# A change to a kernel

A Trainium2 kernel in raw Bass. Each change is traced through the code before it is run; then its result is given, and at the end why.

## The inputs

The reference program's inputs, by name, type and shape:

~~~text
x: float32 [32, 32, 512]
itok_B_0_23: int32 [32]
itok_B_0_2: int32 [32]
L0_cond_W: float32 [512, 512]
L0_cond_b: float32 [512]
L0_cond_lora_As: float32 [32, 512, 16]
L0_cond_lora_Bs: float32 [32, 16, 512]
L0_attn_Wq: float32 [512, 512]
L0_attn_Wk: float32 [512, 128]
L0_attn_Wv: float32 [512, 128]
L0_attn_Wo: float32 [512, 512]
L0_attn_cos: float32 [512, 16]
L0_attn_sin: float32 [512, 16]
L0_cond2_W: float32 [512, 512]
L0_cond2_lora_A: float32 [5, 512, 32]
L0_cond2_lora_B_w: float32 [512, 32]
L0_ffn_router_w: float32 [4, 512]
L0_ffn_A: float32 [4, 16, 512]
L0_ffn_B: float32 [4, 512, 16]
~~~

## The kernel

This version passes the check below. Parts that the changes do not touch are left out, as marked.

~~~python
from contextlib import ExitStack
import numpy as np
import concourse.bass as bass
from concourse import mybir
F32 = mybir.dt.float32
F32R = mybir.dt.float32r
I32 = mybir.dt.int32
ALU = mybir.AluOpType
ACT = mybir.ActivationFunctionType
AX = mybir.AxisListType
P = 128
B, T, D = 32, 32, 512
KT = D // P
G = 4
SEQ = B // G
TOK = SEQ * T
TT = TOK // P
HD, NG, PH = 16, 8, 4
R1, R2 = 16, 32
SLOTS, LABELS = 32, 5
E, R = 4, 16
EW = E * R + E
PAIRS = SEQ // 2
NEG = -3.0e38
STEPS = 9
POOL_SLOTS = 4
C_ID, C_SEL, C_CAUSAL, C_KG, C_SLOT, C_LABEL, C_TRI, C_SIGN, C_N = 0, 128, 384, 416, 420, 428, 432, 464, 465
M_CS, M_BIAS, M_SMALL = 0, 2 * T, 2 * T + KT
M_N = M_SMALL + C_N - C_CAUSAL
W_RAT, W_BW, W_A2T, W_BT, W_N = 0, KT * EW, KT * EW + KT * P, KT * EW + KT * P + 2 * D, KT * EW + KT * P + 3 * D
def rope_rows():
    p = np.arange(P)
    return HD * (NG // 2 * (p // 64) + p % 32 // 8) + 8 * (p // 32 % 2) + p % 8
def shape_constants():
    c = np.zeros((P, C_N), np.float32)
    p = np.arange(P)
    c[:, C_ID:C_ID + P] = np.eye(P)
    c[:, C_SIGN] = np.where(rope_rows() % HD < HD // 2, -1, 1)
    c[:, C_CAUSAL:C_CAUSAL + T] = np.where(np.arange(T)[None] <= (p % T)[:, None], 0, NEG)
    c[:, C_KG:C_KG + NG // 2] = (rope_rows() // HD % (NG // 2))[:, None] == np.arange(NG // 2)
    c[:, C_SLOT:C_SLOT + SEQ] = 2.0 * ((p // R1)[:, None] == np.arange(SEQ))
    c[:, C_LABEL:C_LABEL + 4] = 0.5 * ((p // R2)[:, None] == np.arange(4))
    j_before_e = np.arange(E)[None, :] < np.arange(E)[:, None]
    c[:, C_TRI:C_TRI + 2 * E * E] = np.stack([j_before_e, ~j_before_e], 1).reshape(-1)
    for a in range(4):
        for half in range(2):
            for d in range(HD):
                c[HD * (a + 4 * half) + d, C_SEL + 64 * a + 32 * half + HD * (a % 2) + d] = 1
    return c
def program(nc, xt, xn, idt, wt, wq, wkv, wo, w2, mix_in, small_in, lA, lB, consts, out):
    ctx = ExitStack()
    with ctx:
        def sb(name, shape, dt=F32):
            return ctx.enter_context(nc.sbuf_tensor(name, shape, dt))
        def sem(name):
            return ctx.enter_context(nc.semaphore(name))
        K = sb("K", [P, C_CAUSAL])
        mix = sb("mixed", [P, M_N])
        ids = sb("ids", [1, 2, B], I32)
        Wn = sb("Wn", [P, KT, D])
        W2 = Wn
        WT = [sb(f"WT{i}", [P, KT, D], F32R) for i in "hl"]
        Wqn = sb("Wqn", [P, KT, D])
        Wq = [sb(f"Wq{i}", [P, KT, PH, P], F32R) for i in "hl"]
        Wkv = [sb(f"Wkv{i}", [P, KT, 2, P], F32R) for i in "hl"]
        Won = Wqn
        Wo = [sb(f"Wo{i}", [P, PH, D], F32R) for i in "hl"]
        BT = [sb("BTh", [P, D], F32R),
              sb("BTl", [P, D], F32R)]
        RL = sb("RL", [P, LABELS, KT, EW])
        RS = sb("RS", [P, SEQ, KT, EW])
        xF = [sb(f"xF{i}", [P, KT, TOK]) for i in range(2)]
        xT = [sb(f"xT{i}", [P, KT, TOK], F32R) for i in "hl"]
        A1 = [sb(f"A1{i}", [P, SEQ, R1, KT]) for i in range(2)]
        B1 = [sb(f"B1{i}", [P, D]) for i in range(2)]
        hT = sb("hT", [P, TOK])
        yS = [sb(f"yT{i}", [P, KT, TOK], F32R) for i in "hl"]
        qx = sb("qx", [P, PH, TOK])
        kx = sb("kx", [P, TOK])
        kv = sb("kv", [P, 2, TOK])
        qkc = sb("qkc", [P, PH + 1, TOK])
        qks = sb("qks", [P, PH + 1, TOK])
        sin2 = sb("sin2", [P, T])
        qr = sb("qr", [P, SEQ, PH, T])
        kr = sb("kr", [P, TOK])
        Kbd = sb("Kbd", [P, SEQ, NG // 2, T])
        Vbd = sb("Vbd", [P, SEQ, 2, 2 * HD])
        sm = sb("sm", [P, 2, 2 * NG, T])
        C4 = sm[:].rearrange("p i a b -> p (i a b)")[:, 0:4 * EW].rearrange("p (l n) -> p l n", l=4)
        mx = sb("mx", [P, PAIRS, 2 * NG])
        ex = sb("ex", [P, PAIRS, 2 * NG, T])
        su = sb("su", [P, PAIRS, 2 * NG])
        ri = sb("ri", [P, PAIRS, 2 * NG])
        PT = sb("PT", [P, 2, 4, P])
        RTT = PT[0:EW].rearrange("p i s n -> p (i s n)")[:, 0:D]
        cT = [sb(f"cT{i}", [P, PH, SEQ, T], F32R) for i in "hl"]
        xres = sb("xres", [P, TT, D])
        x1 = sb("x1", [P, 2, TT, D])
        early = x1[:].rearrange("p a t d -> p (a t d)")
        RAT = early[:, W_RAT:W_BW].rearrange("p (c n) -> p c n", c=KT)
        Bw4 = early[:, W_BW:W_A2T].rearrange("p (c m) -> p c m", c=KT)
        A2T = early[:, W_A2T:W_BT].rearrange("p (i k m) -> p i k m", i=2, k=KT)
        Btn = RS[:].rearrange("p s k n -> p (s k n)")[:, 0:D]
        x1T = sb("x1T", [P, TT, KT, P])
        Wkvn = x1T[:].rearrange("p t (k n) m -> p (t k) n m", n=2)
        mid = sb("mid", [P, TT, EW])
        m1 = sb("m1", [P, TT])
        lm = sb("lm", [P, TT, E])
        above = sb("above", [P, TT, E, 2, E])
        rk = sb("rk", [P, TT, E])
        le = sb("le", [P, TT, E])
        gw = sb("gw", [P, TT, E])
        gs = sb("gs", [P, TT])
        gr = sb("gr", [P, TT])
        mg = sb("mg", [P, TT, 2, E * R])
        mgT = sb("mgT", [P, TT, P], F32R)
        bank = [ctx.enter_context(nc.psum_tensor(f"bank{i}", [P, 512], F32)) for i in range(8)]
        FR, SMALL, SC, YB, ZB, XB = bank[0:2], bank[2], bank[3:5], bank[5], bank[6], bank[7]
        d_ids, d_K, d_mix, d_kv, d_o, d_w2, d_small, d_bt, d_xres, d_rs, d_slot_pool = map(
            sem, "d_ids d_K d_mix d_kv d_o d_w2 d_small d_bt d_xres d_rs d_slot_pool".split())
        d_W = [sem(f"d_W{k}") for k in range(KT)]
        d_q = [sem(f"d_q{k}") for k in range(2)]
        d_x = [[sem(f"d_x{i}{h}") for h in range(2)] for i in range(2)]
        d_out = [sem(f"d_out{i}") for i in range(2)]
        d_slot = [sem(f"d_slot{i}") for i in range(2)]
        RTT_ps, RTT_sb, C4_ps, C4_sb, RL_ps, RL_sb, BT_h, zeroed, signed = map(
            sem, "RTT_ps RTT_sb C4_ps C4_sb RL_ps RL_sb BT_h zeroed signed".split())
        WT_h, WT_l, Wq_h, Wq_l, Wkv_h, Wkv_l, Wo_h, Wo_l, BT_l, xT_h, xT_l, yT_h, yT_l, cT_l = map(
            sem, "WT_h WT_l Wq_h Wq_l Wkv_h Wkv_l Wo_h Wo_l BT_l xT_h xT_l yT_h yT_l cT_l".split())
        h_ps, h_sb, y_ps, q_ps, q_sb, kv_ps, kv_sb, kx_sb, k_sin, q_sin, k_cos, q_cos = map(
            sem, "h_ps h_sb y_ps q_ps q_sb kv_ps kv_sb kx_sb k_sin q_sin k_cos q_cos".split())
        k_rope, q_rope, kbd_sb, vs_ps, vbd_sb = map(sem, "k_rope q_rope kbd_sb vs_ps vbd_sb".split())
        sc_ps, masked, maxed, shifted, exped, summed, recip, normed, pt_ps, pt_sb, ctx_ps, ctx_sb = map(
            sem, "sc_ps masked maxed shifted exped summed recip normed pt_ps pt_sb ctx_ps ctx_sb".split())
        wo_ps, x1_sb, x1T_ps, x1T_sb, mid_ps, mid_sb = map(
            sem, "wo_ps x1_sb x1T_ps x1T_sb mid_ps mid_sb".split())
        g_step, g_exp, g_mid, mgT_ps, mgT_h, mgT_l, dl_ps, fin_sb = map(
            sem, "g_step g_exp g_mid mgT_ps mgT_h mgT_l dl_ps fin_sb".split())
        ident = K[:, C_ID:C_ID + P]
        COS, SIN = mix[:, M_CS:M_CS + T], mix[:, M_CS + T:M_CS + 2 * T]
        bias = mix[:, M_BIAS:M_BIAS + KT]
        def small(col, n):
            return mix[:, M_SMALL + col - C_CAUSAL:M_SMALL + col - C_CAUSAL + n]
        def flat(ap):
            return ap.rearrange("p a b -> p (a b)")
        def load_slots(eng, g, seqs, arrived):
            slots = [eng.value_load(ids[0:1, 0, g * SEQ + s:g * SEQ + s + 1], min_val=0, max_val=SLOTS - 1) for s in seqs]
            for s, slot in zip(seqs, slots):
                eng.dma_start(A1[g % 2][:, s].rearrange("p r k -> p (r k)"),
                              lA[bass.ds(slot, 1)].rearrange("a p n -> p (a n)")).then_inc(arrived, 16)
                eng.dma_start(B1[g % 2][R1 * s:R1 * (s + 1), :],
                              lB[bass.ds(slot, 1)].rearrange("a r o -> (a r) o")).then_inc(arrived, 16)
        block = ctx.enter_context(nc.Block())
        @block.sync
        def _(sp):
            xf = xn.rearrange("(g t s) u d -> g t (s u) d", g=G, t=TT)
            of = out.rearrange("(g t s) u d -> g t (s u) d", g=G, t=TT)
            def load_x(g):
                if g >= 2:
                    sp.wait_ge(h_ps, g - 1)
                    sp.wait_ge(xT_l, 2 * (g - 1))
                for h in range(2):
                    sp.dma_start(xF[g % 2][:, 2 * h:2 * h + 2], xt[g, :, 2 * h:2 * h + 2]).then_inc(d_x[g % 2][h], 16)
            def load_labels(g):
                if g:
                    sp.wait_ge(mid_ps, TT * g)
                else:
                    sp.wait_ge(RL_sb, KT)
                    sp.wait_ge(BT_l, 1)
                for s in range(SEQ):
                    label = sp.value_load(ids[0:1, 1, g * SEQ + s:g * SEQ + s + 1], min_val=0, max_val=LABELS - 1)
                    sp.dma_start(RS[:, s].rearrange("p k n -> p (k n)"),
                                 RL[:, bass.ds(label, 1)].rearrange("p a k n -> p (a k n)")).then_inc(d_rs, 16)
            def load_xres(g):
                if g:
                    sp.wait_ge(x1_sb, TT * g)
                for t in range(TT):
                    sp.dma_start(xres[:, t, :], xf[g, t]).then_inc(d_xres, 16)
            def next_slots(g):
                if g >= 2:
                    sp.wait_ge(h_ps, g - 1)
                    sp.wait_ge(y_ps, 2 * (g - 1))
                load_slots(sp, g, range(SEQ), d_slot[g % 2])
            def load_w(k):
                sp.dma_start(Wn[:, k], wt[k]).then_inc(d_W[k], 16)
            def load_ids():
                sp.dma_start(ids[:], idt).then_inc(d_ids, 16)
            def load_wq(i):
                sp.dma_start(Wqn[:, 2 * i:2 * i + 2], wq[:, 2 * i:2 * i + 2]).then_inc(d_q[i], 16)
            def load_constants():
                sp.dma_start(K[:], consts[:, 0:C_CAUSAL]).then_inc(d_K, 16)
            def load_mix():
                sp.dma_start(mix[:], mix_in).then_inc(d_mix, 16)
            def first_slots():
                sp.wait_ge(d_ids, 16)
                load_slots(sp, 0, range(POOL_SLOTS, SEQ), d_slot[0])
            def load_wkv():
                sp.dma_start(Wkvn, wkv).then_inc(d_kv, 16)
            def load_w2():
                sp.wait_ge(WT_l, KT)
                sp.dma_start(W2[:], w2).then_inc(d_w2, 16)
            def load_small():
                sp.dma_start(early[:, 0:W_BT], small_in[:, 0:W_BT]).then_inc(d_small, 16)
            def load_wo():
                sp.wait_ge(Wq_l, KT)
                sp.dma_start(Won[:], wo).then_inc(d_o, 16)
            def load_b():
                sp.dma_start(Btn, small_in[:, W_BT:W_N]).then_inc(d_bt, 16)
            def store_tile(g, t):
                sp.wait_ge(fin_sb, TT * g + t + 1)
                sp.dma_start(of[g, t], x1[:, g % 2, t, :]).then_inc(d_out[g % 2], 16)
            load_mix()
            load_ids()
            load_w(3)
            load_x(0)
            first_slots()
            load_small()
            load_w2()
            load_xres(0)
            load_wkv()
            load_x(1)
            load_wo()
            load_x(2)
            load_b()
            load_constants()
            next_slots(1)
            load_x(3)
            next_slots(2)
            next_slots(3)
            load_labels(0)
            load_labels(1)
            load_xres(1)
            store_tile(0, 0)
            load_xres(2)
            store_tile(0, 1)
            load_labels(2)
            store_tile(1, 0)
            load_xres(3)
            store_tile(1, 1)
            load_labels(3)
            store_tile(2, 0)
            store_tile(2, 1)
            store_tile(3, 0)
            store_tile(3, 1)
            for i in range(2):
                sp.wait_ge(d_out[i], 16 * TT * G // 2)
        @block.scalar
        def _(act):
            def load_w(k):
                act.dma_start(Wn[:, k], wt[k]).then_inc(d_W[k], 16)
            def load_wq(i):
                act.dma_start(Wqn[:, 2 * i:2 * i + 2], wq[:, 2 * i:2 * i + 2]).then_inc(d_q[i], 16)
            def copy(dst, src):
                return nc.scalar.copy(dst, src)
            def load_exp():
                act.wait_ge(zeroed, 1)
                nc.scalar.activation(gs[:], gr[:], ACT.Exp)
            def x_high(g, h):
                act.wait_ge(d_x[g % 2][h], 16 * (g // 2 + 1))
                if g:
                    act.wait_ge(y_ps, 2 * g)
                copy(flat(xT[0][:, 2 * h:2 * h + 2]), flat(xF[g % 2][:, 2 * h:2 * h + 2])).then_inc(xT_h, 1)
            def w_high(k):
                act.wait_ge(d_W[k], 16)
                copy(WT[0][:, k], Wn[:, k]).then_inc(WT_h, 1)
            def wq_high(c):
                act.wait_ge(d_q[c // 2], 16)
                copy(flat(Wq[0][:, c]), Wqn[:, c]).then_inc(Wq_h, 1)
            def wo_high(h):
                act.wait_ge(d_o, 16)
                copy(Wo[0][:, h], Won[:, h]).then_inc(Wo_h, 1)
            def y_high(g, h):
                if g == 0:
                    act.wait_ge(d_mix, 16)
                act.wait_ge(y_ps, 2 * g + h + 1)
                for c in (2 * h, 2 * h + 1):
                    nc.scalar.activation(yS[0][:, c, :], FR[h][:, (c % 2) * TOK:(c % 2 + 1) * TOK], ACT.Identity,
                                         bias=bias[:, c:c + 1]).then_inc(yT_h, 1)
            def swap(dst, src):
                for r in range(0, P, 32):
                    i = copy(dst[r:r + 32], src[r ^ 32:(r ^ 32) + 32])
                return i
            def q_swap(g, h):
                act.wait_ge(q_ps, 2 * g + h + 1)
                swap(flat(qx[:, 2 * h:2 * h + 2]), FR[h][:]).then_inc(q_sb, 1)
            def kv_copy(g):
                act.wait_ge(kv_ps, g + 1)
                copy(flat(kv[:]), SMALL[:]).then_inc(kv_sb, 1)
            def k_swap(g):
                swap(kx[:], SMALL[:, 0:TOK]).then_inc(kx_sb, 1)
            def v_copy(g):
                act.wait_ge(vs_ps, g + 1)
                copy(Vbd[:].rearrange("p s h n -> p (s h n)"), SMALL[:]).then_inc(vbd_sb, 1)
            def rtt_copy():
                act.wait_ge(RTT_ps, 1)
                copy(RTT, YB[0:EW]).then_inc(RTT_sb, 1)
            def b_high():
                act.wait_ge(d_bt, 16)
                nc.scalar.mul(BT[0][:], Btn, 4.0).then_inc(BT_h, 1)
            def rl_copy(k, src):
                act.wait_ge(RL_ps, k + 1)
                copy(RL[:, :, k], src[:, 0:LABELS * EW].rearrange("p (l n) -> p l n", l=LABELS)).then_inc(RL_sb, 1)
            def exp(g, j):
                act.wait_ge(shifted, PAIRS * g + j + 1)
                nc.scalar.activation(flat(ex[:, j]), flat(sm[:, j % 2]), ACT.Exp, scale=HD ** -0.5).then_inc(exped, 1)
            def pt_copy(g, j, src):
                act.wait_ge(pt_ps, PAIRS * g + j + 1)
                copy(flat(PT[:, j % 2]), src[:]).then_inc(pt_sb, 1)
            def ctx_high(g, r, src):
                act.wait_ge(ctx_ps, 2 * g + r + 1)
                copy(cT[0][:, :, 4 * r:4 * r + 4, :].rearrange("p h s t -> p s h t"),
                     src[:].rearrange("p (s h t) -> p s h t", s=4, h=PH)).then_inc(ctx_sb, 1)
            def x1_cols(g, t, src):
                act.wait_ge(x1T_ps, TT * g + t + 1)
                copy(flat(x1T[:, t]), src[:]).then_inc(x1T_sb, 1)
            def gate_exp(g, ts, n=0):
                act.wait_ge(g_step, STEPS * (g + n) + 4)
                nc.scalar.activation(flat(le[:, ts]), flat(lm[:, ts]), ACT.Exp).then_inc(g_exp, 1)
            def mgT_copy(g, ts, src):
                act.wait_ge(mgT_ps, TT * g + ts.stop)
                copy(mgT[:, ts], src[:, 2 * P:4 * P].rearrange("p (t n) -> p t n", t=TT)[:, ts]).then_inc(mgT_h, ts.stop - ts.start)
# ... lines 322 to 385 left out
            pt_copy(1, 1, YB)
            gate_exp(0, slice(0, TT))
            q_swap(2, 0)
            kv_copy(2)
            mgT_copy(0, slice(0, TT), XB)
            k_swap(2)
            ctx_high(1, 0, ZB)
# ... lines 393 to 405 left out
            pt_copy(2, 0, ZB)
            gate_exp(1, slice(0, TT))
            exp(2, 3)
            q_swap(3, 0)
            pt_copy(2, 1, YB)
            q_swap(3, 1)
            kv_copy(3)
            mgT_copy(1, slice(0, TT), XB)
            k_swap(3)
            ctx_high(2, 0, ZB)
# ... lines 416 to 420 left out
            exp(3, 1)
            pt_copy(3, 0, FR[0])
            x1_cols(2, 0, XB)
            x1_cols(2, 1, YB)
            exp(3, 2)
            pt_copy(3, 1, FR[1])
            exp(3, 3)
            ctx_high(3, 0, ZB)
            pt_copy(3, 2, FR[0])
            gate_exp(2, slice(0, TT))
            pt_copy(3, 3, FR[1])
            ctx_high(3, 1, SMALL)
            x1_cols(3, 0, SC[0])
            mgT_copy(2, slice(0, TT), XB)
            gate_exp(3, slice(0, 1))
            x1_cols(3, 1, SC[1])
            gate_exp(3, slice(1, 2), 1)
            mgT_copy(3, slice(0, 1), SC[0])
            mgT_copy(3, slice(1, 2), SC[1])
        @block.gpsimd
        def _(pool):
            def norm(g, j):
                pool.wait_ge(recip, PAIRS * g + j + 1)
                nc.gpsimd.tensor_tensor(ex[:, j], ex[:, j],
                                        ri[:, j, :, None].broadcast_to((P, 2 * NG, T)), ALU.mult).then_inc(normed, 1)
            def shift(g, j):
                pool.wait_ge(maxed, PAIRS * g + j + 1)
                nc.gpsimd.tensor_tensor(sm[:, j % 2], sm[:, j % 2], mx[:, j, :, None].broadcast_to((P, 2 * NG, T)),
                                        ALU.subtract).then_inc(shifted, 1)
            def k_times_cos(g):
                if g == 0:
                    pool.wait_ge(d_mix, 16)
                pool.wait_ge(kv_sb, g + 1)
                nc.gpsimd.tensor_tensor(qkc[:, PH].rearrange("p (s t) -> p s t", t=T), kv[:, 0].rearrange("p (s t) -> p s t", t=T),
                                        COS[:, None, :].broadcast_to((P, SEQ, T)), ALU.mult).then_inc(k_cos, 1)
            def k_times_sin(g):
                if g == 0:
                    pool.wait_ge(signed, 1)
                pool.wait_ge(kx_sb, g + 1)
                nc.gpsimd.tensor_tensor(qks[:, PH].rearrange("p (s t) -> p s t", t=T), kx[:].rearrange("p (s t) -> p s t", t=T),
                                        sin2[:, None, :].broadcast_to((P, SEQ, T)), ALU.mult).then_inc(k_sin, 1)
            def k_sum(g):
                pool.wait_ge(k_sin, g + 1)
                pool.wait_ge(k_cos, g + 1)
                nc.gpsimd.tensor_tensor(kr[:], qkc[:, PH], qks[:, PH], ALU.add).then_inc(k_rope, 1)
            def q_sum(g, h):
                pool.wait_ge(q_sin, 2 * g + h + 1)
                pool.wait_ge(q_cos, 2 * g + h + 1)
                s = slice(2 * h, 2 * h + 2)
                nc.gpsimd.tensor_tensor(qr[:, :, s, :].rearrange("p s h t -> p h s t"),
                                        qkc[:, s].rearrange("p h (s t) -> p h s t", t=T),
                                        qks[:, s].rearrange("p h (s t) -> p h s t", t=T), ALU.add).then_inc(q_rope, 1)
            def k_blocks(g, r):
                pool.wait_ge(k_rope, g + 1)
                nc.gpsimd.tensor_tensor(Kbd[:, 4 * r:4 * r + 4],
                                        kr[:, 4 * T * r:4 * T * (r + 1)].rearrange("p (s t) -> p s t", t=T)[:, :, None].broadcast_to((P, 4, NG // 2, T)),
                                        small(C_KG, NG // 2)[:, None, :, None].broadcast_to((P, 4, NG // 2, T)), ALU.mult).then_inc(kbd_sb, 1)
            def wkv_high():
                pool.wait_ge(d_kv, 16)
                nc.gpsimd.tensor_copy(Wkv[0][:], Wkvn).then_inc(Wkv_h, 1)
            def wkv_low():
                pool.wait_ge(Wkv_h, 1)
                nc.gpsimd.tensor_tensor(Wkv[1][:], Wkvn, Wkv[0][:].bitcast(F32), ALU.subtract).then_inc(Wkv_l, 1)
            def wo_low(h):
                pool.wait_ge(Wo_h, h + 1)
                nc.gpsimd.tensor_tensor(Wo[1][:, h], Won[:, h], Wo[0][:, h].bitcast(F32), ALU.subtract).then_inc(Wo_l, 1)
# ... lines 487 to 555 left out
        def _(dve):
            V = nc.vector
            def x_low(g, h):
                dve.wait_ge(xT_h, 2 * g + h + 1)
                V.tensor_tensor(flat(xT[1][:, 2 * h:2 * h + 2]), flat(xF[g % 2][:, 2 * h:2 * h + 2]),
                                flat(xT[0][:, 2 * h:2 * h + 2].bitcast(F32)), ALU.subtract).then_inc(xT_l, 1)
            def w_low(k):
                dve.wait_ge(WT_h, k + 1)
                V.tensor_tensor(WT[1][:, k], Wn[:, k], WT[0][:, k].bitcast(F32), ALU.subtract).then_inc(WT_l, 1)
            def y_low(g, h):
                dve.wait_ge(yT_h, KT * g + 2 * h + 2)
                for c in (2 * h, 2 * h + 1):
                    V.scalar_tensor_tensor(out=yS[1][:, c], in0=FR[h][:, (c % 2) * TOK:(c % 2 + 1) * TOK], scalar=bias[:, c:c + 1],
                                           in1=yS[0][:, c].bitcast(F32), op0=ALU.add, op1=ALU.subtract).then_inc(yT_l, 1)
            def wq_low(c):
                dve.wait_ge(Wq_h, c + 1)
                V.tensor_tensor(flat(Wq[1][:, c]), Wqn[:, c], flat(Wq[0][:, c].bitcast(F32)), ALU.subtract).then_inc(Wq_l, 1)
            def sine_sign():
                dve.wait_ge(d_mix, 16)
                V.tensor_tensor(sin2[:], SIN, small(C_SIGN, 1).broadcast_to((P, T)), ALU.mult).then_inc(signed, 1)
            def c4_blocks():
                dve.wait_ge(C4_ps, 1)
                V.tensor_tensor(C4, XB[:, None, 0:EW].broadcast_to((P, 4, EW)),
                                small(C_LABEL, 4)[:, :, None].broadcast_to((P, 4, EW)), ALU.mult).then_inc(C4_sb, 1)
            def b_low():
                dve.wait_ge(BT_h, 1)
                V.scalar_tensor_tensor(out=BT[1][:], in0=Btn, scalar=4.0, in1=BT[0][:].bitcast(F32),
                                       op0=ALU.mult, op1=ALU.subtract).then_inc(BT_l, 1)
            def ctx_low(g, r, src):
                dve.wait_ge(ctx_sb, 2 * g + r + 1)
                V.tensor_tensor(cT[1][:, :, 4 * r:4 * r + 4, :].rearrange("p h s t -> p s h t"),
                                src[:].rearrange("p (s h t) -> p s h t", s=4, h=PH),
                                cT[0][:, :, 4 * r:4 * r + 4, :].bitcast(F32).rearrange("p h s t -> p s h t"),
                                ALU.subtract).then_inc(cT_l, 1)
            def adapter_mask(g):
                if g == 0:
                    dve.wait_ge(d_mix, 16)
                dve.wait_ge(h_ps, g + 1)
                V.tensor_tensor(hT[:].rearrange("p (q e t) -> p q e t", e=2, t=T),
                                SMALL[:, 0:2 * T].rearrange("p (e t) -> p e t", e=2)[:, None].broadcast_to((P, SEQ // 2, 2, T)),
                                small(C_SLOT, SEQ).rearrange("p (q e) -> p q e", e=2)[:, :, :, None].broadcast_to((P, SEQ // 2, 2, T)),
                                ALU.mult).then_inc(h_sb, 1)
            def mask(g, j):
                dve.wait_ge(sc_ps, PAIRS * g + j + 1)
                if g or j >= 2:
                    dve.wait_ge(exped, PAIRS * g + j - 1)
                V.tensor_tensor(sm[:, j % 2], SC[j % 2][:].rearrange("p (a s) -> p a s", s=T),
                                small(C_CAUSAL, T)[:, None].broadcast_to((P, 2 * NG, T)), ALU.add).then_inc(masked, 1)
            def top(g, j):
                dve.wait_ge(masked, PAIRS * g + j + 1)
                V.tensor_reduce(mx[:, j], sm[:, j % 2], AX.X, ALU.max).then_inc(maxed, 1)
            def sums(g, j):
                dve.wait_ge(exped, PAIRS * g + j + 1)
                V.tensor_reduce(su[:, j], ex[:, j], AX.X, ALU.add).then_inc(summed, 1)
                dve.wait_ge(summed, PAIRS * g + j + 1)
                V.reciprocal(ri[:, j], su[:, j]).then_inc(recip, 1)
            def q_cosine(g, h):
                s = slice(2 * h, 2 * h + 2)
                dve.wait_ge(q_sb, 2 * g + h + 1)
                if g:
                    dve.wait_ge(q_rope, 2 * g)
                V.tensor_tensor(qkc[:, s].rearrange("p h (s t) -> p (h s) t", t=T), FR[h][:].rearrange("p (a t) -> p a t", t=T),
                                COS[:, None, :].broadcast_to((P, 2 * SEQ, T)), ALU.mult).then_inc(q_cos, 1)
            def q_sine(g, h):
                s = slice(2 * h, 2 * h + 2)
                dve.wait_ge(q_sb, 2 * g + h + 1)
                if g:
                    dve.wait_ge(q_rope, 2 * g)
                else:
                    dve.wait_ge(signed, 1)
                V.tensor_tensor(qks[:, s].rearrange("p h (s t) -> p (h s) t", t=T), qx[:, s].rearrange("p h (s t) -> p (h s) t", t=T),
                                sin2[:, None, :].broadcast_to((P, 2 * SEQ, T)), ALU.mult).then_inc(q_sin, 1)
            def residual(g, t, src):
                dve.wait_ge(wo_ps, TT * g + t + 1)
                dve.wait_ge(d_xres, 16 * (TT * g + TT))
                if g >= 2:
                    dve.wait_ge(d_out[g % 2], 16 * TT * (g // 2))
                V.tensor_tensor(x1[:, g % 2, t], src[:], xres[:, t], ALU.add).then_inc(x1_sb, 1)
            def gate_step(ins):
                ins.then_inc(g_step, 1)
# ... lines 636 to 652 left out
            def gate_weigh(g, ts, n=0):
                dve.wait_ge(g_step, STEPS * (g + n) + 6)
                dve.wait_ge(g_exp, g + n + 1)
                gate_step(V.scalar_tensor_tensor(out=gw[:, ts], in0=rk[:, ts], scalar=1.5, in1=le[:, ts],
                                                 op0=ALU.is_lt, op1=ALU.mult))
                dve.wait_ge(g_step, STEPS * (g + n) + 7)
                gate_step(V.tensor_reduce(gs[:, ts], gw[:, ts], AX.X, ALU.add))
                dve.wait_ge(g_step, STEPS * (g + n) + 8)
                gate_step(V.reciprocal(gr[:, ts], gs[:, ts]))
            def gate_rows(g, t, n=0):
                dve.wait_ge(g_step, STEPS * (g + n) + 9)
                for i in range(2):
                    V.scalar_tensor_tensor(out=mg[:, t, i].rearrange("p (e r) -> p e r", e=E),
                                           in0=mid[:, t, 0:E * R].rearrange("p (e r) -> p e r", e=E), scalar=gr[:, t:t + 1],
                                           in1=gw[:, t, :, None].broadcast_to((P, E, R)), op0=ALU.mult,
                                           op1=ALU.mult).then_inc(g_mid, 1)
            def mgT_low(g, ts, src):
                dve.wait_ge(mgT_h, TT * g + ts.stop)
                V.tensor_tensor(mgT[E * R:P, ts], src[E * R:P, 2 * P:4 * P].rearrange("p (t n) -> p t n", t=TT)[:, ts],
                                mgT[E * R:P, ts].bitcast(F32), ALU.subtract).then_inc(mgT_l, ts.stop - ts.start)
            def finish(g, t, src):
                dve.wait_ge(dl_ps, TT * g + t + 1)
                V.tensor_tensor(x1[:, g % 2, t], src[:], x1[:, g % 2, t], ALU.add).then_inc(fin_sb, 1)
# ... lines 676 to 725 left out
            adapter_mask(2)
            top(1, 1)
            residual(0, 0, XB)
            y_low(2, 0)
            mask(1, 2)
            y_low(2, 1)
            mask(1, 3)
            top(1, 2)
            residual(0, 1, YB)
            x_low(3, 0)
            sums(1, 1)
            gate_rank(0, slice(0, TT), XB)
            gate_weigh(0, slice(0, TT))
            gate_rows(0, 0)
            gate_rows(0, 1)
            top(1, 3)
            sums(1, 2)
            q_cosine(2, 0)
            mgT_low(0, slice(0, TT), XB)
            q_sine(2, 0)
            x_low(3, 1)
            ctx_low(1, 0, ZB)
            sums(1, 3)
            finish(0, 0, XB)
            finish(0, 1, YB)
            q_cosine(2, 1)
            q_sine(2, 1)
            mask(2, 0)
            top(2, 0)
            ctx_low(1, 1, ZB)
            sums(2, 0)
            mask(2, 1)
            top(2, 1)
            residual(1, 0, XB)
            adapter_mask(3)
            mask(2, 2)
            mask(2, 3)
            sums(2, 1)
            top(2, 2)
            top(2, 3)
            residual(1, 1, YB)
            y_low(3, 0)
            y_low(3, 1)
            sums(2, 2)
            gate_rank(1, slice(0, TT), XB)
            gate_weigh(1, slice(0, TT))
            gate_rows(1, 0)
            sums(2, 3)
            gate_rows(1, 1)
            q_cosine(3, 0)
            q_sine(3, 0)
            q_cosine(3, 1)
            q_sine(3, 1)
            mgT_low(1, slice(0, TT), XB)
            finish(1, 0, XB)
            finish(1, 1, YB)
            ctx_low(2, 0, ZB)
            mask(3, 0)
            mask(3, 1)
            top(3, 0)
            ctx_low(2, 1, ZB)
            top(3, 1)
            mask(3, 2)
            sums(3, 0)
            residual(2, 0, XB)
            top(3, 2)
            sums(3, 1)
            residual(2, 1, YB)
            mask(3, 3)
            top(3, 3)
            sums(3, 2)
            sums(3, 3)
            ctx_low(3, 0, ZB)
            gate_rank(2, slice(0, TT), XB)
            gate_weigh(2, slice(0, TT))
            residual(3, 0, SC[0])
            gate_rows(2, 0)
            gate_rows(2, 1)
            ctx_low(3, 1, SMALL)
            mgT_low(2, slice(0, TT), XB)
            residual(3, 1, SC[1])
            gate_rank(3, slice(0, 1), SC[0])
            gate_weigh(3, slice(0, 1))
            finish(2, 0, XB)
            gate_rows(3, 0)
            gate_rank(3, slice(1, 2), SC[1], 1)
            gate_weigh(3, slice(1, 2), 1)
            mgT_low(3, slice(0, 1), SC[0])
            gate_rows(3, 1, 1)
            finish(2, 1, YB)
            mgT_low(3, slice(1, 2), SC[1])
            finish(3, 0, SC[0])
            finish(3, 1, SC[1])
        @block.tensor
        def _(pe):
            def mm(dst, lhsT, rhs, start, stop):
                return nc.tensor.matmul(dst, lhsT, rhs, start=start, stop=stop)
            def mm3(dst, lhsT, rhs, start, stop):
                mm(dst, lhsT[0], rhs[0], start, False)
                mm(dst, lhsT[0], rhs[1], False, False)
                return mm(dst, lhsT[1], rhs[0], False, stop)
            def tr(dst, src, n=P):
                return nc.tensor.transpose(dst, src, ident[0:n, 0:n])
            def adapter_in(g):
                pe.wait_ge(d_slot[g % 2], 16 * 2 * (SEQ * (g // 2 + 1) - (0 if g % 2 else POOL_SLOTS)))
                if g == 0:
                    pe.wait_ge(d_slot_pool, 16 * 2 * POOL_SLOTS)
                for h in range(2):
                    pe.wait_ge(d_x[g % 2][h], 16 * (g // 2 + 1))
                w = A1[g % 2][:].rearrange("p s r k -> p (s r) k")
                if g:
                    pe.wait_ge(vbd_sb, g)
                for k in range(KT):
                    for q in range(SEQ // 2):
                        i = mm(SMALL[2 * R1 * q:2 * R1 * (q + 1), 0:2 * T], w[:, 2 * R1 * q:2 * R1 * (q + 1), k],
                               xF[g % 2][:, k, 2 * T * q:2 * T * (q + 1)], k == 0, k == KT - 1)
                i.then_inc(h_ps, 1)
            def y_product(c, k, u, r, first=False):
                nc.tensor.matmul(FR[c // 2][:, (c % 2) * TOK:(c % 2 + 1) * TOK], WT[u][:, k, P * c:P * (c + 1)], xT[r][:, k],
                                 start=first, stop=False, skip_group_check=True)
            def y_first(h):
                for k in (2 * h, 2 * h + 1):
                    pe.wait_ge(WT_h, k + 1)
                    pe.wait_ge(xT_h, h + 1)
                    for c in range(KT):
                        y_product(c, k, 0, 0, c % 2 == 0 and k == 0)
                for k in (2 * h, 2 * h + 1):
                    pe.wait_ge(xT_l, h + 1)
                    for c in range(KT):
                        y_product(c, k, 0, 1)
                    pe.wait_ge(WT_l, k + 1)
                    for c in range(KT):
                        y_product(c, k, 1, 0)
            def y_base(g, c):
                pe.wait_ge(xT_l, 2 * (g + 1))
                pe.wait_ge(q_cos, 2 * (g - 1) + c // 2 + 1)
                for k in range(KT):
                    y_product(c, k, 0, 0, c % 2 == 0 and k == 0)
                    y_product(c, k, 0, 1)
                    y_product(c, k, 1, 0)
            def y_adapter(g, h):
                pe.wait_ge(h_sb, g + 1)
                for c in (2 * h, 2 * h + 1):
                    dst = FR[h][:, (c % 2) * TOK:(c % 2 + 1) * TOK]
                    i = nc.tensor.matmul(dst, B1[g % 2][:, P * c:P * (c + 1)], hT[:], start=False, stop=True, skip_group_check=True)
                i.then_inc(y_ps, 1)
            def q_tile(g, q):
                if g == 0:
                    pe.wait_ge(Wq_l, KT)
                pe.wait_ge(yT_l, KT * (g + 1))
                dst = FR[q // 2][:, (q % 2) * TOK:(q % 2 + 1) * TOK]
                for c in range(KT):
                    i = mm3(dst, [w[:, c, q] for w in Wq], [z[:, c] for z in yS], c == 0, c == KT - 1)
                if q % 2:
                    i.then_inc(q_ps, 1)
            def kv_tile(g, n):
                if g == 0:
                    pe.wait_ge(Wkv_l, 1)
                pe.wait_ge(yT_l, KT * (g + 1))
                for c in range(KT):
                    i = mm3(SMALL[:, TOK * n:TOK * (n + 1)], [w[:, c, n] for w in Wkv], [z[:, c] for z in yS], c == 0, c == KT - 1)
                if n:
                    i.then_inc(kv_ps, 1)
            def v_spread(g):
                if g == 0:
                    pe.wait_ge(d_K, 16)
                pe.wait_ge(kx_sb, g + 1)
                for s in range(SEQ):
                    for a in range(4):
                        i = mm(SMALL[T * a:T * (a + 1), 64 * s:64 * (s + 1)], kv[:, 1, T * s:T * (s + 1)],
                               K[:, C_SEL + 64 * a:C_SEL + 64 * (a + 1)], True, True)
                i.then_inc(vs_ps, 1)
            def fold_router():
                pe.wait_ge(d_small, 16)
                pe.wait_ge(d_w2, 16)
                for c in range(KT):
                    i = mm(YB[0:EW], RAT[:, c], W2[:, c], c == 0, c == KT - 1)
                i.then_inc(RTT_ps, 1)
            def fold_label_b():
                for c in range(KT):
                    i = mm(XB[:, 0:EW], Bw4[:, c], RAT[:, c], c == 0, c == KT - 1)
                i.then_inc(C4_ps, 1)
            def fold_labels(k, dst):
                pe.wait_ge(RTT_sb, 1)
                pe.wait_ge(C4_sb, 1)
                pe.wait_ge(d_K, 16)
                if k == 3:
                    pe.wait_ge(RL_sb, 1)
                mm(dst[:, 0:LABELS * EW], RTT[:, P * k:P * (k + 1)], ident[0:EW, None, 0:EW].broadcast_to((EW, LABELS, EW)), True, False)
                mm(dst[:, 0:4 * EW], A2T[:, 0, k], C4.rearrange("p l n -> p (l n)"), False, False)
                mm(dst[:, 4 * EW:LABELS * EW], A2T[:, 1, k], C4[:, 3], False, True).then_inc(RL_ps, 1)
            def scores(g, r):
                pe.wait_ge(q_rope, 2 * g + 2)
                if g or r:
                    pe.wait_ge(masked, PAIRS * g + 2 * r)
                pe.wait_ge(kbd_sb, 2 * g + r + 1)
                for s in range(4):
                    for i in range(2):
                        rows = slice(P // 2 * i, P // 2 * (i + 1))
                        m = mm(SC[i][:, P * s:P * (s + 1)], qr[rows, 4 * r + s].rearrange("p h t -> p (h t)"),
                               Kbd[rows, 4 * r + s].rearrange("p g t -> p (g t)"), True, True)
                        if s == 3:
                            m.then_inc(sc_ps, 1)
            def p_transposes(g, j, dst):
                if g == 0 and j < 2:
                    pe.wait_ge(RL_sb, KT)
                if 0 < g < G - 1 and j >= 2:
                    pe.wait_ge(fin_sb, TT * g)
                pe.wait_ge(normed, PAIRS * g + j + 1)
                for s in range(4):
                    i = tr(dst[:, P * s:P * (s + 1)], flat(ex[:, j])[:, P * s:P * (s + 1)])
                i.then_inc(pt_ps, 1)
            def context(g, r, dst):
                pe.wait_ge(pt_sb, PAIRS * g + 2 * (r + 1))
                pe.wait_ge(vbd_sb, g + 1)
                if r:
                    pe.wait_ge(cT_l, 2 * g + 1)
                for s in range(4):
                    for q in range(NG // 2):
                        half, rows = q // 2, slice(2 * T * (q % 2), 2 * T * (q % 2 + 1))
                        i = mm(dst[2 * HD * q:2 * HD * (q + 1), P * s:P * (s + 1)], Vbd[rows, 4 * r + s, half],
                               PT[rows, half, s], True, True)
                i.then_inc(ctx_ps, 1)
            def project(g, t, half, dst):
                pe.wait_ge(cT_l, 2 * g + t + 1)
                if g == 0:
                    pe.wait_ge(Wo_l, PH)
                for h in (2 * half, 2 * half + 1):
                    i = mm3(dst[:], [c[:, h, 4 * t:4 * t + 4].rearrange("p s t -> p (s t)") for c in cT],
                            [w[:, h] for w in Wo], h == 0, h == PH - 1)
                if half:
                    i.then_inc(wo_ps, 1)
            def x1_transposes(g, t, dst):
                pe.wait_ge(x1_sb, TT * g + t + 1)
                for k in range(KT):
                    i = tr(dst[:, P * k:P * (k + 1)], x1[:, g % 2, t, P * k:P * (k + 1)])
                i.then_inc(x1T_ps, 1)
            def mid_logits(g, t, dst):
                pe.wait_ge(x1T_sb, TT * g + t + 1)
                pe.wait_ge(d_rs, 16 * SEQ * (g + 1))
                for k in range(KT):
                    for s in range(4):
                        i = mm(dst[T * s:T * (s + 1), P * t:P * t + EW], x1T[:, t, k, T * s:T * (s + 1)], RS[:, 4 * t + s, k],
                               k == 0, k == KT - 1)
                i.then_inc(mid_ps, 1)
            def mid_transpose(g, t, dst):
                pe.wait_ge(g_mid, 2 * (TT * g + t + 1))
                tr(dst[:, P * (TT + t):P * (TT + t + 1)], flat(mg[:, t])).then_inc(mgT_ps, 1)
            def delta(g, t, dst, copied=TT):
                pe.wait_ge(mgT_l, TT * g + copied)
                if g == 0:
                    pe.wait_ge(BT_l, 1)
                mm(dst[:], mgT[:, t], BT[0][:], True, False)
                mm(dst[:], mgT[:, t], BT[1][:], False, True).then_inc(dl_ps, 1)
            y_first(0)
            y_first(1)
            adapter_in(0)
            y_adapter(0, 0)
            y_adapter(0, 1)
            fold_router()
            fold_label_b()
            q_tile(0, 2)
            q_tile(0, 0)
            q_tile(0, 1)
            q_tile(0, 3)
            kv_tile(0, 0)
            kv_tile(0, 1)
            y_base(1, 0)
            fold_labels(0, ZB)
            fold_labels(1, YB)
            fold_labels(2, XB)
            fold_labels(3, ZB)
            v_spread(0)
            scores(0, 0)
            adapter_in(1)
            y_base(1, 2)
            y_base(1, 1)
            y_base(1, 3)
            y_adapter(1, 0)
            y_adapter(1, 1)
            scores(0, 1)
            kv_tile(1, 0)
            kv_tile(1, 1)
            q_tile(1, 0)
            q_tile(1, 1)
            q_tile(1, 2)
            q_tile(1, 3)
            p_transposes(0, 0, ZB)
            p_transposes(0, 1, YB)
            y_base(2, 0)
            y_base(2, 1)
            context(0, 0, ZB)
            p_transposes(0, 2, YB)
            p_transposes(0, 3, XB)
            v_spread(1)
            scores(1, 0)
            context(0, 1, ZB)
            y_base(2, 2)
            project(0, 0, 0, XB)
            y_base(2, 3)
            adapter_in(2)
            project(0, 0, 1, XB)
            y_adapter(2, 0)
            y_adapter(2, 1)
            scores(1, 1)
            project(0, 1, 0, YB)
            project(0, 1, 1, YB)
            kv_tile(2, 0)
            q_tile(2, 0)
            x1_transposes(0, 0, XB)
            x1_transposes(0, 1, YB)
            p_transposes(1, 0, ZB)
            mid_logits(0, 0, XB)
            mid_logits(0, 1, XB)
            p_transposes(1, 1, YB)
            q_tile(2, 1)
            kv_tile(2, 1)
            mid_transpose(0, 0, XB)
            mid_transpose(0, 1, XB)
            context(1, 0, ZB)
            q_tile(2, 2)
            q_tile(2, 3)
            delta(0, 0, XB)
            y_base(3, 0)
            delta(0, 1, YB)
            y_base(3, 1)
            p_transposes(1, 2, YB)
            p_transposes(1, 3, XB)
            v_spread(2)
            context(1, 1, ZB)
            scores(2, 0)
            project(1, 0, 0, XB)
            project(1, 0, 1, XB)
            project(1, 1, 0, YB)
            y_base(3, 2)
            adapter_in(3)
            scores(2, 1)
            project(1, 1, 1, YB)
            y_base(3, 3)
            y_adapter(3, 0)
            x1_transposes(1, 0, XB)
            y_adapter(3, 1)
            x1_transposes(1, 1, YB)
            p_transposes(2, 0, ZB)
            mid_logits(1, 0, XB)
            mid_logits(1, 1, XB)
            p_transposes(2, 1, YB)
            q_tile(3, 0)
            q_tile(3, 1)
            q_tile(3, 2)
            q_tile(3, 3)
            kv_tile(3, 0)
            kv_tile(3, 1)
            mid_transpose(1, 0, XB)
            mid_transpose(1, 1, XB)
            context(2, 0, ZB)
            delta(1, 0, XB)
            delta(1, 1, YB)
            v_spread(3)
            p_transposes(2, 2, YB)
            p_transposes(2, 3, XB)
            scores(3, 0)
            context(2, 1, ZB)
            project(2, 0, 0, XB)
            scores(3, 1)
            project(2, 0, 1, XB)
            project(2, 1, 0, YB)
            project(2, 1, 1, YB)
            p_transposes(3, 0, FR[0])
            x1_transposes(2, 0, XB)
            x1_transposes(2, 1, YB)
            p_transposes(3, 1, FR[1])
            mid_logits(2, 0, XB)
            mid_logits(2, 1, XB)
            context(3, 0, ZB)
            p_transposes(3, 2, FR[0])
            p_transposes(3, 3, FR[1])
            project(3, 0, 0, SC[0])
            project(3, 0, 1, SC[0])
            context(3, 1, SMALL)
            mid_transpose(2, 0, XB)
            x1_transposes(3, 0, SC[0])
            mid_transpose(2, 1, XB)
            project(3, 1, 0, SC[1])
            project(3, 1, 1, SC[1])
            mid_logits(3, 0, SC[0])
            delta(2, 0, XB)
            x1_transposes(3, 1, SC[1])
            delta(2, 1, YB)
            mid_logits(3, 1, SC[1])
            mid_transpose(3, 0, SC[0])
            mid_transpose(3, 1, SC[1])
            delta(3, 0, SC[0], 1)
            delta(3, 1, SC[1])
def kernel(**inputs):
    import concourse.bacc as bacc
    from concourse.bass_utils import run_bass_kernel_spmd
    a = {k: np.asarray(v) for k, v in inputs.items()}
    def tiles(w):
        return w.reshape(KT, P, -1).transpose(1, 0, 2)
    x = a["x"]
    bw, a2, fB = a["L0_cond2_lora_B_w"], a["L0_cond2_lora_A"], a["L0_ffn_B"]
    rat = tiles(np.concatenate([a["L0_ffn_A"].reshape(E * R, D), a["L0_ffn_router_w"]], 0).T).reshape(P, -1)
    bw4 = np.tile(tiles(bw), (1, 1, 4)).reshape(P, -1)
    a2t = np.concatenate([a2[i:i + 4].transpose(0, 2, 1).reshape(4 * R2, D) for i in range(2)], 1)
    bt = np.tile(fB.transpose(0, 2, 1).reshape(E * R, D), (2, 1))
    rows = rope_rows()
    cs = [a[n][0:T].T[rows % HD] for n in ("L0_attn_cos", "L0_attn_sin")]
    laid = [
        ("xt", x.reshape(G, TOK, KT, P).transpose(0, 3, 2, 1)),
        ("xn", x),
        ("idt", np.stack([a["itok_B_0_23"], a["itok_B_0_2"]])[None]),
        ("wt", a["L0_cond_W"].T.reshape(KT, P, D)),
        ("wq", tiles(a["L0_attn_Wq"].reshape(D, NG, PH, HD).transpose(0, 2, 1, 3).reshape(D, PH, P)[:, :, rows].reshape(D, D))),
        ("wkv", tiles(np.stack([a["L0_attn_Wk"][:, rows], a["L0_attn_Wv"]], 1).reshape(D, 2 * P)).reshape(P, KT, 2, P)),
        ("wo", a["L0_attn_Wo"].reshape(NG, PH, HD, D).transpose(0, 2, 1, 3).reshape(P, PH, D)),
        ("w2", tiles(a["L0_cond2_W"])),
        ("mix", np.concatenate([*cs, a["L0_cond_b"].reshape(KT, P).T, shape_constants()[:, C_CAUSAL:]], 1)),
        ("small", np.concatenate([rat, bw4, a2t, bt], 1)),
        ("la", a["L0_cond_lora_As"].reshape(SLOTS, KT, P, R1).transpose(0, 2, 3, 1).reshape(SLOTS, P, R1 * KT)),
        ("lb", a["L0_cond_lora_Bs"]),
        ("constants", shape_constants()),
    ]
    nc = bacc.Bacc("TRN2", target_bir_lowering=False, num_devices=1)
    arrays, args = {}, []
    for name, v in laid:
        arrays[name] = np.ascontiguousarray(v)
        args.append(nc.dram_tensor(name, arrays[name].shape, mybir.dt.from_np(arrays[name].dtype), kind="ExternalInput").ap())
    args.append(nc.dram_tensor("out", (B, T, D), F32, kind="ExternalOutput").ap())
    program(nc, *args)
    r = run_bass_kernel_spmd(nc, [arrays], core_ids=[0])
    return r.results[0]["out"]
~~~

## The check

Each version is built for the chip and then run in the instruction-level simulator with its race detector on. The run must end, and the outputs must be finite and agree with the reference within bounds. A version can fail by a data race, a semaphore race, a deadlock, NaN or inf, wrong values, a read of memory that it has not written, or a refusal by the build. The simulator fills memory that was never written with NaN and refuses most reads of bytes that still belong to an earlier tile. The race detector takes semaphore waits and drains, with what follows from them, as order. Queue order serves between TensorE's matmuls and transposes, except in the row-tile case below; on another engine it does not order a compute instruction's write after an earlier compute instruction's read, whatever the distance. It also counts as data races, when nothing orders them, two engines on one PSUM bank and 32-partition quadrant, reads included; two matmuls from different row tiles of one tiling mode into one bank and quadrant; and two Pool instructions in which different Q7 cores both read or both write the same 16 partitions, the cores being counted from each operand's start partition. A wait on an engine's compute instruction covers its earlier compute instructions. Most reads of SBUF or PSUM bytes last written under another tensor's name are refused, padding included.

## Change 1, to the kernel above

~~~diff
--- before.py
+++ after.py
@@ -863,12 +863,16 @@
                     y_product(c, k, 0, 0, c % 2 == 0 and k == 0)
                     y_product(c, k, 0, 1)
                     y_product(c, k, 1, 0)
-            def y_adapter(g, h):
+            def y_adapter(g):
                 pe.wait_ge(h_sb, g + 1)
-                for c in (2 * h, 2 * h + 1):
-                    dst = FR[h][:, (c % 2) * TOK:(c % 2 + 1) * TOK]
-                    i = nc.tensor.matmul(dst, B1[g % 2][:, P * c:P * (c + 1)], hT[:], start=False, stop=True, skip_group_check=True)
-                i.then_inc(y_ps, 1)
+                for swap in range(2):
+                    for n in range(2):
+                        for e in range(2):
+                            rows, c = slice(P // 2 * e, P // 2 * (e + 1)), 2 * (e ^ swap) + n
+                            i = nc.tensor.matmul(FR[c // 2][:, (c % 2) * TOK + P * e:(c % 2) * TOK + P * (e + 1)],
+                                                 B1[g % 2][rows, P * c:P * (c + 1)], hT[rows, P * e:P * (e + 1)],
+                                                 start=False, stop=True, skip_group_check=True)
+                i.then_inc(y_ps, 2)
             def q_tile(g, q):
                 if g == 0:
                     pe.wait_ge(Wq_l, KT)
@@ -980,8 +984,7 @@
             y_first(0)
             y_first(1)
             adapter_in(0)
-            y_adapter(0, 0)
-            y_adapter(0, 1)
+            y_adapter(0)
             fold_router()
             fold_label_b()
             q_tile(0, 2)
@@ -1001,8 +1004,7 @@
             y_base(1, 2)
             y_base(1, 1)
             y_base(1, 3)
-            y_adapter(1, 0)
-            y_adapter(1, 1)
+            y_adapter(1)
             scores(0, 1)
             kv_tile(1, 0)
             kv_tile(1, 1)
@@ -1025,8 +1027,7 @@
             y_base(2, 3)
             adapter_in(2)
             project(0, 0, 1, XB)
-            y_adapter(2, 0)
-            y_adapter(2, 1)
+            y_adapter(2)
             scores(1, 1)
             project(0, 1, 0, YB)
             project(0, 1, 1, YB)
@@ -1062,9 +1063,8 @@
             scores(2, 1)
             project(1, 1, 1, YB)
             y_base(3, 3)
-            y_adapter(3, 0)
+            y_adapter(3)
             x1_transposes(1, 0, XB)
-            y_adapter(3, 1)
             x1_transposes(1, 1, YB)
             p_transposes(2, 0, ZB)
             mid_logits(1, 0, XB)
~~~

### Trace

1. The diff, hunk by hunk.
- Hunk 1: `y_adapter(g, h)` becomes `y_adapter(g)`. Four matmuls with K=128, N=256 become eight with K=64, N=128. They read `B1[g % 2][rows]` and `hT[rows]`, write `FR[0]` and `FR[1]`, and end in one `then_inc(y_ps, 2)` in place of two increments of 1.
- Hunks 2 to 4: the two calls for g = 0, 1, 2 merge into one each.
- Hunk 5: g = 3 merges; its second half now stands before `x1_transposes(1, 0, XB)`.

2. The loop by hand, with `c = 2 * (e ^ swap) + n`, bank `FR[c // 2]`, columns from `(c % 2) * 256 + 128 * e`.
- m1: swap 0, n 0, e 0: rows 0:64, c 0, FR[0], columns 0:128.
- m2: swap 0, n 0, e 1: rows 64:128, c 2, FR[1], 128:256.
- m3: swap 0, n 1, e 0: rows 0:64, c 1, FR[0], 256:384.
- m4: swap 0, n 1, e 1: rows 64:128, c 3, FR[1], 384:512.
- m5: swap 1, n 0, e 0: rows 0:64, c 2, FR[1], 0:128.
- m6: swap 1, n 0, e 1: rows 64:128, c 0, FR[0], 128:256.
- m7: swap 1, n 1, e 0: rows 0:64, c 3, FR[1], 256:384.
- m8: swap 1, n 1, e 1: rows 64:128, c 1, FR[0], 384:512.
Each pair (c, e) occurs once, so all 512 columns of both banks get exactly one adapter product. The pattern is the same for every g.

3. Are the values unchanged? `adapter_mask` writes `hT` as `SMALL[:, 0:2 * T]` times `small(C_SLOT, SEQ)`, which is `2.0 * ((p // R1) == s)`. Partition p is nonzero only in the 32 tokens of sequence p // 16. Tokens 0:128 are sequences 0 to 3, partitions 0:64. Tokens 128:256 are sequences 4 to 7, partitions 64:128. `B1` holds sequence s on rows `R1 * s:R1 * (s + 1)`, the same split. The terms dropped from each contraction are products with zero, so the sums stay the same.

4. Does accumulation hold? Every new matmul has `start=False`. `y_product` passes `first` for `c % 2 == 0 and k == 0`, and the even c of each bank is issued before the odd one: `y_base(1, 0)` before `y_base(1, 1)`, `y_base(1, 2)` before `y_base(1, 3)`. All `y_base` calls of a group precede `y_adapter(g)`, including `y_base(3, 3)` before `y_adapter(3)`. Every column's bit is then set on all four quadrants, so m1 to m8 add onto the base product.

5. Are the operands legal? `lhsT` is [64, 128] and `rhs` is [64, 128], both F32 in SBUF, both starting at partition 0 or both at 64. The output is [128, 128] fp32 starting at partition 0, inside one bank. The Trainium skill, TensorE: Matmul & The Clock Gate, states that the row tile position follows the start partition of the operands, at 0, 32, 64 or 96. Starts 0 and 64 meet that rule, so e = 0 and e = 1 are two row tiles of one tiling mode, 64 rows by 128 columns. No buffer is added.

6. Who writes the bytes read? `hT` is written whole by `adapter_mask(g)`, covered by `pe.wait_ge(h_sb, g + 1)`, which is kept. `B1[g % 2]` is filled by `load_slots` and covered by the `d_slot` and `d_slot_pool` waits in `adapter_in(g)`, earlier on the same queue. Both reads are closed.

7. Do the two row tiles meet in one bank and quadrant? M = 128, so every matmul writes all four quadrants. Within swap 0 the tiles are apart: rows 0:64 go to FR[0], rows 64:128 to FR[1]. Within swap 1 they are apart too, with the banks exchanged. Across the swap they are not. FR[1] is written by m2 and m4 from rows 64:128, then by m5 and m7 from rows 0:64. FR[0] is written by m1 and m3 from rows 0:64, then by m6 and m8 from rows 64:128.

8. What orders m4 and m5? They are adjacent in the queue: m4 from rows 64:128 into FR[1] 384:512, m5 from rows 0:64 into FR[1] 0:128. The loop body holds no `wait_ge`, no drain and no increment; the only wait is `h_sb` before m1, and the only increment is on m8. Disjoint columns do not help. The Trainium skill, PSUM — Partial Sum Buffer, states that different row tiles cannot access one bank at the same time, that software has to synchronise them, and that two such writes into one bank and quadrant raised the collision error when measured. The check accepts queue order between TensorE instructions except across row tiles, and counts this pairing as a data race. `skip_group_check=True` adds no wait. The pairs m2/m5 and m1/m6 have the same fault. `scores` also uses two row tiles, but binds each to its own bank through `SC[i]` with `rows` chosen by the same `i`; the new loop exchanges the banks halfway.

9. Does `y_ps` stay sound with steps of 2? The values reached are now 2, 4, 6, 8. Waiters: `y_high` at `2 * g + h + 1`, so 1 and 2 for g = 0, 7 and 8 for g = 3; `x_high` at `2 * g`; `next_slots` at `2 * (g - 1)`. An odd threshold is met by the single jump to the next even value, from one increment on one engine. All increments come from the TensorE queue in order, so each wait has one increment that meets it. Whether the builder or detector objects to a skipped value is not shown by the printed lines; `mgT_h` is incremented by `ts.stop - ts.start`, which is 2, so the amount itself is in use. The first such wait comes after m8 in any case, later than the m4/m5 pair.

10. Can the merge deadlock? For g = 0 to 2 the two increments were back to back with no wait between them that differed. For g = 3 the count 8 now arrives before `x1_transposes(1, 0, XB)`, earlier than before. The count 7 arrives four matmuls later, with no new wait in front of it. No cycle arises. The ScalarE order is partly left out, and the verdict does not rest on it.

11. Is the earlier write of FR[1] for g = 3 safe? `y_base(3, 2)` waits `q_cos` at 2·2 + 1 + 1 = 6, which covers the readers of the previous contents, and it precedes `y_adapter(3)`. The removed wait `h_sb` at 4 is the same one that is kept. ScalarE reads FR[0] only after all eight writes, so no engine pair overlaps there.

12. Weighing. Values, accumulation bits, operand shapes and semaphore counts close. The open fault is step 8: matmuls of two row tiles write FR[1], and then FR[0], on all quadrants with only queue order between them. This does not depend on the schedule and is met in `y_adapter(0)` at m5, before any waiter on `y_ps` fires. The forecast is a data race on PSUM bank FR[1].

Verdict before the run: it fails with a data race (chance of passing: 6 in 100).

### Result

The version failed with a data race.

~~~text
PsumBankConflict: PSUM bank conflict (core 0): PE WRITE(bank1) and the earlier PE WRITE(bank1) both use PSUM bank 1, partitions 0-31, and nothing orders them: the earlier instruction is PE instruction #68 and engine PE is only synchronized with PE instructions through #64. PSUM collision: two Tensor Engine matmuls from different row tiles (stationary operands at SBUF partitions 64 and 0, tiling mode 64x128) write the same PSUM bank quadrant (partitions 0-127 and 0-127) without ordering. The PE array runs different row tiles of one tiling mode concurrently; on trn2 this is NRT error 1004 (PSUM_COLLISION) at 4 or more fp32 columns per matmul and silently wrong sums at 1-2 columns.
Prior Instruction I-2077 :  PE Matmult out=[dt.float32@bank1_set+384:[[512, 128], [1, 128]]] in=[dt.float32@hT_set+16512:[[256, 64], [1, 128]], dt.float32@B10_set+33152:[[512, 64], [1, 128]]] start_tensor_calc=False stop_tensor_calc=True tile_size=(64, 128) tile_position=(64, 0) 
Current Instruction I-2078 :  PE Matmult out=[dt.float32@bank1_set:[[512, 128], [1, 128]]] in=[dt.float32@hT_set:[[256, 64], [1, 128]], dt.float32@B10_set+256:[[512, 64], [1, 128]]] start_tensor_calc=False stop_tensor_calc=True tile_size=(64, 128) tile_position=(0, 0) 
~~~

## Trying a fix

Step 8 found it: I-2077, PE #68, is m4 from partition 64; I-2078 is m5 from partition 0. Both write bank1, `FR[1]`, while PE is synchronized only through #64. Repair: m5 must wait for m4's completion, which also covers m1 to m3.

~~~diff
--- before.py
+++ after.py
@@ -131,4 +131,5 @@
             sem, "h_ps h_sb y_ps q_ps q_sb kv_ps kv_sb kx_sb k_sin q_sin k_cos q_cos".split())
         k_rope, q_rope, kbd_sb, vs_ps, vbd_sb = map(sem, "k_rope q_rope kbd_sb vs_ps vbd_sb".split())
+        y_half = sem("y_half")
         sc_ps, masked, maxed, shifted, exped, summed, recip, normed, pt_ps, pt_sb, ctx_ps, ctx_sb = map(
             sem, "sc_ps masked maxed shifted exped summed recip normed pt_ps pt_sb ctx_ps ctx_sb".split())
@@ -867,4 +868,7 @@
                 pe.wait_ge(h_sb, g + 1)
                 for swap in range(2):
+                    if swap:
+                        i.then_inc(y_half, 1)
+                        pe.wait_ge(y_half, g + 1)
                     for n in range(2):
                         for e in range(2):
~~~

m4 raises `y_half` to g + 1 and m5 waits for it, so both banks change row tile only after m1 to m4 complete. The increment precedes its wait on the same queue, so no deadlock arises, and the next increment follows the wait. Between groups the `q_cos` waits order the tiles. The remaining risk is the `y_ps` step of 2, which skips the odd thresholds of `y_high`; it looks small. Chance of passing: 88 in 100.

The patched version passed the check.

The run passed: it confirms that a wait on m4 between the halves is enough for the check, and that `then_inc(y_ps, 2)` with its odd thresholds is accepted; the patched version was not run on a chip. The patch cures the fault. It gives up the overlap of the two halves at the bank exchange, but keeps the eight smaller matmuls, the row tiles side by side within a half, and the merged calls.

## Why change 1 failed

The rule stands in the message and in the Trainium skill, PSUM — Partial Sum Buffer: different row tiles of one tiling mode may not write one bank and quadrant at the same time, and software must synchronise them. The original `y_adapter` used all 128 rows per matmul, so queue order sufficed there. A chip would be harmed: these matmuls write 128 columns, and message and skill page both give error 1004 from 4 columns up (not run on a chip).

The trace in hindsight. The forecast was right, and step 8 decided it, with the banks and columns of step 2. Two counts in side remarks are loose: in step 9 `ts.stop - ts.start` is 2 only for `slice(0, TT)` and 1 for the two slices of g = 3, and in step 10 the count 7 comes after the eighth matmul instead of the second, six instructions later (the extra columns streamed equal four of the new matmuls). The failing run stopped at this pair, so of the other pairs named there m2/m5 in FR[1] is not reported and m1/m6 in FR[0] is not reached; the `y_half` wait orders both in the patched version. The doubt in step 9 about a skipped `y_ps` value is settled for the check: the patched version keeps the increment of 2 and passed. Step 10 leaned partly on the left-out ScalarE order and said so.

To carry over. When a matmul is split into row tiles (here operands starting at partitions 0 and 64), list bank and quadrants per tile; wherever a quadrant of a bank passes from one row tile to another of the same tiling mode, look for a semaphore wait that covers the earlier tile's last matmul there, directly or through other engines, or for a drain, since queue order and disjoint columns do not separate them.
